# A change to a kernel

A Trainium2 kernel in raw Bass. Each change is traced through the code before it is run; then its result is given, and at the end why.

## The inputs

The reference program's inputs, by name, type and shape:

~~~text
L0_attn_hidden_states: float32 [2, 1024, 128]
L0_attn_in_proj_w: float32 [512, 128]
L0_attn_conv_w: float32 [256, 4]
L0_attn_conv_b: float32 [256]
L0_attn_out_proj_w: float32 [128, 256]
L0_attn_log_dt: float32 [256]
L0_attn_A_re: float32 [256, 16]
L0_attn_A_im: float32 [256, 16]
L0_attn_C_re: float32 [256, 16]
L0_attn_C_im: float32 [256, 16]
L0_attn_D_skip: float32 [256]
L0_ffn_wqkv: float32 [2, 128, 1536]
L0_ffn_q_scale: float32 [2, 64]
L0_ffn_k_scale: float32 [2, 64]
L0_ffn_wo: float32 [2, 512, 128]
L0_ffn_ln_g: float32 [2, 128]
L0_ffn_ln_b: float32 [2, 128]
L0_ffn_w1: float32 [2, 128, 682]
L0_ffn_b1: float32 [2, 682]
L0_ffn_w2: float32 [2, 341, 128]
L0_ffn_b2: float32 [2, 128]
~~~

## The kernel

This version passes the check below. Parts that the changes do not touch are left out, as marked.

~~~python
from contextlib import ExitStack
import numpy as np
import concourse.bass as bass
from concourse import mybir
F32 = mybir.dt.float32
BF16 = mybir.dt.bfloat16
ALU = mybir.AluOpType
ACT = mybir.ActivationFunctionType
AX = mybir.AxisListType
P = 128
B, N = 2, 1024
T = B * N
TILES = T // P
SEQ_TILES = N // P
CHUNK = 512
CHUNKS = T // CHUNK
D = 128
H, DH = 8, 64
INNER = H * DH
WIN = 64
DEPTH = 2
HID = D * 4 * 2 // 3
HB = [(f, min(P, HID - f)) for f in range(0, HID, P)]
EPS = 1e-5
MASKED = -1e38
C_ID, C_CEN, C_ONE, C_FLAG, C_W = 0, P, 2 * P, 3 * P, 3 * P + TILES
NPAR = 10
INITS = 8
DIN, NS = 2 * D, 16
GC = P // NS
GR = DIN // GC
TV = list(range(16)) + [16 * a for a in range(8)] + [16 * a + 1 for a in range(8)] + [P]
NTV = len(TV)
SEL = 2 * P - GC
POWER_STEPS = 20
AHEAD = 3
TRING = 8
ARENA = 37920
MIX_LOADS = 8
PI_A = 6.28125
PI_B = float(np.float32(np.round((2 * np.pi - PI_A) * 2 ** 20) / 2 ** 20))
PI_C = float(np.float32(2 * np.pi - PI_A - PI_B))
PI_IN = 3.1415925
MAGIC = 1.5 * 2 ** 23
T_BANKS = 2
def bc(ap, shape):
    return ap.to_broadcast(list(shape))
def build(nc, ins, kpad, out):
    with ExitStack() as ctx:
        def sb(name, shape, dt=F32):
            return ctx.enter_context(nc.sbuf_tensor(name, shape, dt))
        def sem(name):
            return ctx.enter_context(nc.semaphore(name))
        consts = sb("consts", [P, C_W])
        ident = consts[:, C_ID:C_ID + P]
        center = consts[:, C_CEN:C_CEN + P]
        ones = consts[:, C_ONE:C_ONE + P]
        flag = consts[:, C_FLAG:C_FLAG + TILES]
        ident_bf = sb("ident_bf", [P, P], BF16)
        masks = sb("masks", [P, TILES, P], BF16)
        par = sb("par", [P, NPAR])
        x_main = sb("x_main", [P, T])
        xa = sb("xa", [P, 1 + T])
        xb = sb("xb", [P, 1 + T])
        wqkv = sb("wqkv", [P, 3 * INNER])
        wo = sb("wo", [P, INNER // P, D])
        w1 = sb("w1", [P, 2 * HID])
        w2 = sb("w2", [P, len(HB), D])
        exp_half = sb("exp_half", [P, TILES])
        kT = sb("kT", [P, 4, 4, WIN])
        v = [sb(f"v{i}", [P, H, DH + 1]) for i in range(2)]
        vmix = [sb(f"vmix{i}", [P, H, DH + 1]) for i in range(2)]
        ssum = sb("ssum", [P, 2 * H])
        smax = sb("smax", [P, 2 * H])
        rn = sb("rn", [P, 2 * H])
        mx = sb("mx", [P, H])
        rsum = sb("rsum", [P, H])
        vare = sb("vare", [P, TILES])
        rstd = sb("rstd", [P, TILES])
        arena = sb("arena", [P, ARENA])
        def carver(at):
            def take(*shape):
                nonlocal at
                n = int(np.prod(shape))
                ap = arena[:, at:at + n]
                at += n
                assert at <= ARENA, at
                names = "abcde"[:len(shape)]
                if len(shape) > 1:
                    ap = ap.rearrange(f"p ({' '.join(names)}) -> p {' '.join(names)}",
                                      **{k: v_ for k, v_ in zip(names, shape)})
                return ap
            return take
        common = 2 * CHUNK + CHUNK
        ln = (par[:, 0:1], par[:, 1:2])
        take = carver(0)
        sqf = take(2, CHUNK)
        diag = take(4, P)
        raw_c = take(SEQ_TILES, 2, DH)
        raw_s = take(SEQ_TILES, 2, DH)
        qks = take(DEPTH, 2, DH)
        rot_a = take(DEPTH, TILES, 2, DH)
        rot_b = take(DEPTH, TILES, 2, DH)
        raw_m = take(2, P)
        hs = [take(P) for _ in range(2)]
        sq = [take(2 * INNER) for _ in range(2)]
        t12 = take(4, 2 * INNER)
        t1 = [t12[:, i, :] for i in range(2)]
        t2 = [t12[:, 2 + i, :] for i in range(2)]
        qkn = take(2 * INNER)
        qT = take(4, P)
        prob = take(2, 4, P)
        pT = take(2, 4, P)
        on = take(H, DH)
        oT = take(4, P)
        hsh = take(2, CHUNK)
        y = take(T)
        gel = take(2, CHUNK)
        hid = take(2, CHUNK)
        take = carver(common)
        v_t = take(2, GR, P)
        g_t = take(2, GR, P)
        xs = take(2, TILES, P)
# ... lines 124 to 145 left out
        kp = ipk.rearrange("p k h -> p (k h)")[:, 0:4 * P].rearrange("p (a t) -> p a t", a=2)
        pre = g_t[:, 1].rearrange("p g t -> p (g t)")
        grow, ph, kk = (t12.rearrange("p i c -> p (i c)")[:, i * GR * NTV:(i + 1) * GR * NTV] for i in range(3))
        kscr = kT.rearrange("p a b c -> p (a b c)")
        nca = cw.rearrange("p k h -> p (k h)")[:, 0:2 * GR * 8].rearrange("p (c g a) -> p c g a", c=2, g=GR)
        bank = [ctx.enter_context(nc.psum_tensor(f"bank{i}", [P, CHUNK], F32)) for i in range(8)]
        QK = [bank[0], bank[1]]
        SC = [bank[2], bank[3]]
        TB = [bank[4], bank[5]]
        OB = [bank[6], bank[7]]
        WO = bank[7][:, 384:512]
        s_const = sem("s_const")
        s_mask = sem("s_mask")
        s_raw = sem("s_raw")
        s_x = [sem(f"s_x{c}") for c in range(CHUNKS)]
        s_wa = sem("s_wa")
        s_wf = sem("s_wf")
        s_rot = sem("s_rot")
        s_init = sem("s_init")
        s_hs = sem("s_hs")
        s_qk = sem("s_qk")
        s_sq = sem("s_sq")
        s_t12 = sem("s_t12")
        s_ss = sem("s_ss")
        s_ssm = sem("s_ssm")
        s_rn = sem("s_rn")
        s_add = sem("s_add")
        s_qkn = sem("s_qkn")
        s_T = sem("s_T")
        s_Tf = sem("s_Tf")
        s_sc = sem("s_sc")
        s_mx = sem("s_mx")
        s_exp = sem("s_exp")
        s_pv = sem("s_pv")
        s_vm = sem("s_vm")
        s_rs = sem("s_rs")
        s_on = sem("s_on")
        s_wo = sem("s_wo")
        s_res = sem("s_res")
        s_hsh = sem("s_hsh")
        s_cen = sem("s_cen")
        s_csb = sem("s_csb")
        s_sqf = sem("s_sqf")
        s_var = sem("s_var")
        s_vare = sem("s_vare")
        s_rstd = sem("s_rstd")
# ... lines 192 to 238 left out
        s_op = sem("s_op")
        s_mix = sem("s_mix")
        s_out = sem("s_out")
        K_SLOT = {(0, 0): 0, (1, 0): 1, (1, 1): 2, (0, 1): 3}
        def xa_count(layers, m):
            return (layers + 2 * m + 1) * CHUNKS
        def t_before(s):
            if isinstance(s, int):
                return sum(len(t_names(r)) for r in range(s))
            return t_before(4) + 6 * (s - 4)
        def t_base(lx):
            return lx * (6 * TILES)
        def steps(eng, step):
            for s in range(4):
                step(s, s % 2)
            with eng.Fori(0, (TILES - 4) // 2) as i:
                step(2 * i + 4, 0)
                step(2 * i + 5, 1)
            for s in range(TILES, TILES + 4):
                step(s, s % 2)
        def past(s, lag):
            return not isinstance(s, int) or s >= lag
        def live(s, lag):
            return not isinstance(s, int) or 0 <= s - lag < TILES
        def t_names(s):
            lags = (("oT", 4), ("qT", 2), ("kT", 2), ("pT0", 3), ("pT1", 3), ("v", 1))
            return [n for n, lag in lags if live(s, lag)]
        def t_uses(s):
            even = t_before(s if isinstance(s, int) else 4) % 2
            return {n: (t_before(s) + j, (even + j) % 2) for j, n in enumerate(t_names(s))}
        def norm_banks(c, ways):
            return (bank[0], bank[1], bank[1]) if ways == 1 else (bank[c % 2], bank[2 + c % 2], bank[6 + c % 2])
        def norm_shift(dve, n, n_plain, c, src, ready):
            k = (n - n_plain) * CHUNKS + c
            if c > 1:
                dve.wait_ge(s_cen, n * CHUNKS + c - 1)
            first = int(c % (N // CHUNK) == 0)
            at = c * CHUNK + 1
            dve.wait_ge(*ready)
            dve.tensor_copy(hsh[0:64, c % 2, :], src[0:64, at:at + CHUNK])
            if first:
                dve.memset(hsh[64:128, c % 2, 0:1], 0.0)
            dve.tensor_copy(hsh[64:128, c % 2, first:CHUNK],
                            src[64:128, at - 1 + first:at - 1 + CHUNK]).then_inc(s_hsh, 1)
        def norm_center(pe, n, c, ways, rhs, ready):
            pe.wait_ge(*ready)
            if c >= ways:
                pe.wait_ge(s_csb, n * CHUNKS + c + 1 - ways)
            pe.matmul(norm_banks(c, ways)[0][:, :], center, rhs, start=True, stop=True).then_inc(s_cen, 1)
        def norm_square(act, n, c, ways, dst, off):
            k = n * CHUNKS + c
            src = norm_banks(c, ways)[0]
            act.wait_ge(s_cen, k + 1)
            if c > 1:
                act.wait_ge(s_var, k - 1)
            act.activation(sqf[:, c % 2, :], src[:, :], ACT.Square).then_inc(s_sqf, 1)
            act.activation(dst[:, off + c * CHUNK:off + (c + 1) * CHUNK], src[:, :], ACT.Copy).then_inc(s_csb, 1)
        def norm_var(pe, n, c, ways):
            k = n * CHUNKS + c
            pe.wait_ge(s_sqf, k + 1)
            if c >= ways:
                pe.wait_ge(s_yn if ways == 1 else s_vare, k + 1 - ways)
            for j in range(4):
                last = pe.matmul(norm_banks(c, ways)[2][:, j:j + 1], sqf[:, c % 2, j * P:(j + 1) * P],
                                 ones[:, 0:1], start=True, stop=True, skip_group_check=True)
            last.then_inc(s_var, 1)
        def norm_vare(dve, n, c, ways):
            dve.wait_ge(s_var, n * CHUNKS + c + 1)
            dve.tensor_scalar(vare[:, 4 * c:4 * c + 4], norm_banks(c, ways)[2][:, 0:4], 1.0 / D, EPS,
                              ALU.mult, ALU.add).then_inc(s_vare, 1)
        def norm_pow(pool, n, c):
            pool.wait_ge(s_vare, n * CHUNKS + c + 1)
            pool.tensor_tensor(rstd[:, 4 * c:4 * c + 4], vare[:, 4 * c:4 * c + 4], exp_half[:, 0:4],
                               ALU.pow).then_inc(s_rstd, 1)
        def norm_diag(dve, n, c):
            k = n * CHUNKS + c
            dve.wait_ge(s_rstd, k + 1)
            if c:
                dve.wait_ge(s_rb, k)
            dve.tensor_tensor(diag[:, :, :], bc(ident.unsqueeze(1), (P, 4, P)),
                              bc(rstd[:, 4 * c:4 * c + 4].unsqueeze(2), (P, 4, P)), ALU.mult).then_inc(s_diag, 1)
        def norm_spread(pe, n, c, ways):
            pe.wait_ge(s_diag, n * CHUNKS + c + 1)
            if c >= ways > 1:
                pe.wait_ge(s_yn, n * CHUNKS + c + 1 - ways)
            pe.matmul(norm_banks(c, ways)[1][:, :], ones, diag[:, :, :].rearrange("p a b -> p (a b)"),
                      start=True, stop=True).then_inc(s_rb, 1)
        def norm_scale(dve, n, c, ways, dst, off, gb):
            k = n * CHUNKS + c
            dve.wait_ge(s_rb, k + 1)
            dve.wait_ge(s_csb, k + 1)
            d = dst[:, off + c * CHUNK:off + (c + 1) * CHUNK]
            dve.tensor_tensor(d, d, norm_banks(c, ways)[1][:, :], ALU.mult).then_inc(s_yn, 1)
            dve.wait_ge(s_yn, k + 1)
            if gb is not None:
                dve.tensor_scalar(d, d, gb[0], gb[1], ALU.mult, ALU.add).then_inc(s_y, 1)
            else:
                dve.sem_inc(s_y, 1)
                dve.sem_inc(s_xa, 1)
        def norm_pe(pe, n, src, ready):
            for k in range(CHUNKS + 2):
                if k < CHUNKS:
                    norm_center(pe, n, k, 2, src[:, k * CHUNK:(k + 1) * CHUNK], ready(k))
                if 1 <= k <= CHUNKS:
                    norm_var(pe, n, k - 1, 2)
                if k >= 2:
                    norm_spread(pe, n, k - 2, 2)
        def norm_act(act, n, dst, off):
            for c in range(CHUNKS):
                norm_square(act, n, c, 2, dst, off)
        def norm_pool(pool, n, beside=None):
            for c in range(CHUNKS):
                norm_pow(pool, n, c)
                if beside is not None:
                    beside(c)
        def norm_dve(dve, n, dst, off, gb, beside=None):
            for k in range(CHUNKS + 1):
                if k < CHUNKS:
                    norm_vare(dve, n, k, 2)
                if k:
                    norm_diag(dve, n, k - 1)
                if k < CHUNKS and beside is not None:
                    beside(k)
                if k:
                    norm_scale(dve, n, k - 1, 2, dst, off, gb)
        def tail_chunk(s, lag=0):
            return s - lag - TILES if isinstance(s, int) and 0 <= s - lag - TILES < CHUNKS - 1 else None
        def attention_pe(pe, lx, n):
            pe.wait_ge(s_wa, (lx + 1) * 32)
            base, tb = lx * TILES, t_base(lx)
            def done(s, lag):
                return base + s - lag + 1
            def take(uses, name):
                n, b = uses[name]
                if not isinstance(n, int) or n >= T_BANKS:
                    pe.wait_ge(s_Tf, tb + n - 1)
                return TB[b]
            def add_masks(s):
                if past(s, 3):
                    pe.wait_ge(s_exp, done(s, 3))
                for r in range(2):
                    pe.matmul(SC[r][:, :], ident_bf[:, :], bc(masks[:, bass.ds(s - 2, 1), :], (P, 4, P)),
                              start=True, stop=False, skip_group_check=True)
            def step(s, p):
                uses = t_uses(s)
                c = tail_chunk(s)
                if c is not None:
                    if c == 0:
                        pe.wait_ge(s_sq, base + TILES)
                    norm_center(pe, n, c, 1, hsh[:, c % 2, :], (s_hsh, (lx * CHUNKS) + c + 1))
                if live(s, 0):
                    pe.wait_ge(s_hs, done(s, 0))
                    if past(s, 1):
                        pe.wait_ge(s_sq, done(s, 1))
                    for j in range(2):
                        pe.matmul(QK[j][:, :], hs[p], wqkv[:, j * INNER:(j + 1) * INNER],
                                  start=True, stop=True).then_inc(s_qk, 1)
                if live(s, 4):
                    pe.wait_ge(s_on, done(s, 4))
                    bk = take(uses, "oT")
                    for j in range(4):
                        last = pe.transpose(bk[:, j * P:(j + 1) * P],
                                            on[:, 2 * j:2 * j + 2, :].rearrange("p a b -> p (a b)"), ident)
                    last.then_inc(s_T, 1)
                if live(s, 2):
                    pe.wait_ge(s_qkn, done(s, 2))
                    bk = take(uses, "qT")
                    for j in range(4):
                        last = pe.transpose(bk[:, j * P:(j + 1) * P], qkn[:, j * P:(j + 1) * P], ident)
                    last.then_inc(s_T, 1)
                    if live(s, 3):
                        add_masks(s)
                    bk = take(uses, "kT")
                    for j in range(4):
                        last = pe.transpose(bk[:, j * P:(j + 1) * P], qkn[:, INNER + j * P:INNER + (j + 1) * P], ident)
                    last.then_inc(s_T, 1)
                def prob_t(r):
                    bk = take(uses, f"pT{r}")
                    for j in range(4):
                        last = pe.transpose(bk[:, j * P:(j + 1) * P], prob[:, r, j, :], ident)
                    last.then_inc(s_T, 1)
                if live(s, 3):
                    pe.wait_ge(s_exp, done(s, 3))
                    prob_t(0)
                if tail_chunk(s, 1) is not None:
                    norm_spread(pe, n, tail_chunk(s, 1), 1)
                if live(s, 4):
                    pe.wait_ge(s_Tf, tb + uses["oT"][0] + 1)
                    for j in range(4):
                        last = pe.matmul(WO, wo[:, j, :], oT[:, j, :], start=(j == 0), stop=(j == 3),
                                         skip_group_check=True)
                    last.then_inc(s_wo, 1)
                if live(s, 3):
                    prob_t(1)
                if c is not None:
                    norm_var(pe, n, c, 1)
                if live(s, 2):
                    if not live(s, 3):
                        pe.wait_ge(s_Tf, tb + uses["kT"][0] + 1)
                        add_masks(s)
                    for hb in range(4):
                        for w in range(2):
                            ka = K_SLOT[(p, 0)]
                            kb = K_SLOT[(p, 1)] if w else K_SLOT[(1 - p, 1)]
                            for r in range(2):
                                last = pe.matmul(
                                    SC[r][WIN * w:WIN * (w + 1), hb * P:(hb + 1) * P],
                                    qT[DH * r:DH * (r + 1), hb, WIN * w:WIN * (w + 1)],
                                    kT[DH * r:DH * (r + 1), hb, ka:kb + 1:kb - ka, :],
                                    start=False, stop=True, skip_group_check=True)
                    last.then_inc(s_sc, 1)
                if live(s, 1):
                    bk = take(uses, "v")
                    pe.matmul(bk[:, :], hs[1 - p], wqkv[:, 2 * INNER:3 * INNER],
                              start=True, stop=True).then_inc(s_T, 1)
                if live(s, 3):
                    pe.wait_ge(s_Tf, tb + uses["pT1"][0] + 1)
                    pe.wait_ge(s_vm, done(s, 3))
                    if past(s, 4):
                        pe.wait_ge(s_on, done(s, 4))
                        pe.wait_ge(s_res, done(s, 4))
                    q = 1 - p
                    for h in range(H):
                        for w, vv in ((0, vmix[q]), (1, v[q])):
                            last = pe.matmul(OB[h // 4][WIN * w:WIN * (w + 1), (h % 4) * 65:(h % 4 + 1) * 65],
                                             pT[:, h % 2, h // 2, WIN * w:WIN * (w + 1)], vv[:, h, :],
                                             start=True, stop=True, skip_group_check=True)
                    last.then_inc(s_pv, 1)
            steps(pe, step)
        def attention_act(act, lx, n):
            base, tb = lx * TILES, t_base(lx)
            def done(s, lag):
                return base + s - lag + 1
            def empty(uses, name, dst, pattern, **sizes):
                n, b = uses[name]
                act.wait_ge(s_T, tb + n + 1)
                act.activation(dst, TB[b][:, :].rearrange(pattern, **sizes), ACT.Copy).then_inc(s_Tf, 1)
            def step(s, p):
                uses = t_uses(s)
                if live(s, 4):
                    empty(uses, "oT", oT, "p (j c) -> p j c", j=4)
                if tail_chunk(s) is not None:
                    norm_square(act, n, tail_chunk(s), 1, y, 0)
                if live(s, 2):
                    empty(uses, "qT", qT, "p (j c) -> p j c", j=4)
                    a, c = K_SLOT[(p, 0)], K_SLOT[(p, 1)]
                    empty(uses, "kT", kT[:, :, a:c + 1:c - a, :], "p (j h c) -> p j h c", j=4, h=2)
                if live(s, 3):
                    for r in range(2):
                        empty(uses, f"pT{r}", pT[:, r, :, :], "p (j c) -> p j c", j=4)
                if live(s, 0):
                    if past(s, 2):
                        act.wait_ge(s_ss, done(s, 2))
                    for j in range(2):
                        act.wait_ge(s_t12, 2 * (base + s) + j + 1)
                        last = act.activation(sq[p][:, j * INNER:(j + 1) * INNER], QK[j][:, :], ACT.Square)
                    last.then_inc(s_sq, 1)
                if live(s, 2):
                    act.wait_ge(s_mx, done(s, 2))
                    for r in range(2):
                        for j in range(4):
                            last = act.activation(prob[:, r, j, :], SC[r][:, j * P:(j + 1) * P], ACT.Exp,
                                                  bias=mx[:, 4 * r + j:4 * r + j + 1])
                    last.then_inc(s_exp, 1)
                if live(s, 1):
                    if past(s, 3):
                        act.wait_ge(s_pv, done(s, 3))
                    if past(s, 2):
                        act.wait_ge(s_vm, done(s, 2))
                    empty(uses, "v", v[1 - p][:, :, 0:DH], "p (h c) -> p h c", h=H)
            steps(act, step)
        def attention_dve(dve, lx, l, n):
            base, tb = lx * TILES, t_base(lx)
            def done(s, lag):
                return base + s - lag + 1
            def stage(s, p):
                if past(s, 2):
                    dve.wait_ge(s_T, tb + t_before(s))
                dve.tensor_tensor(hs[p][64:128, 0:1], xa[64:128, bass.ds(s * P, 1)],
                                  flag[64:128, bass.ds(s, 1)], ALU.mult)
                dve.tensor_copy(hs[p][0:64, :], xa[0:64, bass.ds(s * P + 1, P)])
                dve.tensor_copy(hs[p][64:128, 1:P], xa[64:128, bass.ds(s * P + 1, P - 1)]).then_inc(s_hs, 1)
            def shift(c):
                norm_shift(dve, n, n - lx, c, xb, (s_res, base + (c + 1) * (CHUNK // P)))
            def step(s, p):
                c = tail_chunk(s)
                if c == 0:
                    shift(0)
                if live(s, 0):
                    stage(s, p)
                if live(s, 4):
                    dve.wait_ge(s_pv, done(s, 4))
                    for g in range(2):
                        ob = OB[g][:, 0:260].rearrange("p (h d) -> p h d", h=4)
                        last = dve.reciprocal(rsum[:, 4 * g:4 * g + 4].unsqueeze(2), ob[:, :, 64:65])
                    last.then_inc(s_rs, 1)
                    dve.wait_ge(s_rs, done(s, 4))
                    for g in range(2):
                        ob = OB[g][:, 0:260].rearrange("p (h d) -> p h d", h=4)
                        last = dve.tensor_tensor(on[:, 4 * g:4 * g + 4, :], ob[:, :, 0:64],
                                                 bc(rsum[:, 4 * g:4 * g + 4].unsqueeze(2), (P, 4, DH)), ALU.mult)
                    last.then_inc(s_on, 1)
                if live(s, 2):
                    dve.wait_ge(s_Tf, tb + t_before(s))
                    dve.tensor_copy(vmix[p][0:64, :, :], v[p][0:64, :, :])
                    dve.tensor_copy(vmix[p][64:128, :, :], v[1 - p][64:128, :, :]).then_inc(s_vm, 1)
                if live(s, 1):
                    dve.wait_ge(s_sq, done(s, 1))
                    dve.tensor_reduce(ssum[:, :], sq[1 - p].rearrange("p (h d) -> p h d", d=DH), AX.X,
                                      ALU.add).then_inc(s_ss, 1)
                if live(s, 0):
                    if past(s, 2):
                        dve.wait_ge(s_qkn, done(s, 2))
                    row = l * TILES + s
                    ta = rot_a.rearrange("p l t a d -> p (l t) a d")[:, bass.ds(row, 1), :, :]
                    tbb = rot_b.rearrange("p l t a d -> p (l t) a d")[:, bass.ds(row, 1), :, :]
                    for j in range(2):
                        dve.wait_ge(s_qk, 2 * (base + s) + j + 1)
                        src = QK[j][:, :].rearrange("p (h d) -> p h d", h=H)
                        o1 = t1[p][:, j * INNER:(j + 1) * INNER].rearrange("p (h d) -> p h d", h=H)
                        o2 = t2[p][:, j * INNER:(j + 1) * INNER].rearrange("p (h d) -> p h d", h=H)
                        dve.tensor_tensor(o1, src, bc(ta[:, :, j, :], (P, H, DH)), ALU.mult)
                        dve.tensor_tensor(o2[:, :, 0:32], src[:, :, 32:64], bc(tbb[:, :, j, 0:32], (P, H, 32)),
                                          ALU.mult)
                        dve.tensor_tensor(o2[:, :, 32:64], src[:, :, 0:32], bc(tbb[:, :, j, 32:64], (P, H, 32)),
# ... lines 564 to 575 left out
                if live(s, 4):
                    dve.wait_ge(s_wo, done(s, 4))
                    t = s - 4
                    dve.tensor_tensor(xb[:, bass.ds(t * P + 1, P)], xa[:, bass.ds(t * P + 1, P)], WO,
                                      ALU.add).then_inc(s_res, 1)
                if live(s, 2):
                    dve.wait_ge(s_sc, done(s, 2))
                    if past(s, 3):
                        dve.wait_ge(s_exp, done(s, 3))
                    for r in range(2):
                        last = dve.tensor_reduce(mx[:, 4 * r:4 * r + 4], SC[r][:, :].rearrange("p (h d) -> p h d", d=P),
# ... lines 587 to 593 left out
            def clip(s):
                dve.wait_ge(s_ss, done(s, 1))
                if past(s, 2):
                    dve.wait_ge(s_rn, done(s, 2))
                dve.tensor_scalar(smax[:, :], ssum[:, :], 1e-24, None, ALU.max).then_inc(s_ssm, 1)
            steps(dve, step)
        def attention_pool(pool, lx, n):
            base, tb = lx * TILES, t_base(lx)
            def done(s, lag):
                return base + s - lag + 1
            def step(s, p):
                if live(s, 1):
                    if past(s, 2):
                        pool.wait_ge(s_qkn, done(s, 2))
                    pool.wait_ge(s_ssm, done(s, 1))
                    pool.tensor_tensor(rn[:, :], smax[:, :], exp_half[:, :], ALU.pow).then_inc(s_rn, 1)
                    pool.wait_ge(s_rn, done(s, 1))
                    pool.wait_ge(s_add, done(s, 1))
                    if live(s, 2):
                        pool.wait_ge(s_T, tb + t_uses(s)["kT"][0] + 1)
                    pool.tensor_tensor(qkn.rearrange("p (h d) -> p h d", d=DH),
                                       t1[1 - p].rearrange("p (h d) -> p h d", d=DH),
                                       bc(rn[:, :].unsqueeze(2), (P, 2 * H, DH)), ALU.mult).then_inc(s_qkn, 1)
                if live(s, 0):
                    pool.wait_ge(s_t12, 2 * done(s, 0))
                    pool.tensor_tensor(t1[p], t1[p], t2[p], ALU.add).then_inc(s_add, 1)
                if tail_chunk(s) is not None:
                    norm_pow(pool, n, tail_chunk(s))
            steps(pool, step)
        FB = len(HB)
        LAST = CHUNKS - 1
        def up(u):
            return bank[2 + 2 * (u % 2)], bank[3 + 2 * (u % 2)]
        def ffn_pe(pe, lx, n, m):
            pe.wait_ge(s_wf, (lx + 1) * (16 * (FB + 2)))
            pe.wait_ge(s_exp, (lx + 1) * TILES)
            pe.wait_ge(s_Tf, t_base(lx + 1))
            pe.wait_ge(s_res, (lx + 1) * TILES)
            norm_center(pe, n, LAST, 1, hsh[:, LAST % 2, :], (s_hsh, (lx + 1) * CHUNKS))
            kb = lx * (CHUNKS * FB)
            def down(u):
                c, f = divmod(u, FB)
                _, w = HB[f]
                if f == 0:
                    if c > 1:
                        pe.wait_ge(s_xa, xa_count(lx, m) + c - 1)
                pe.wait_ge(s_hid, kb + u + 1)
                last = pe.matmul(bank[6 + c % 2][:, :], w2[0:w, f, :], hid[0:w, u % 2, :],
                                 start=(f == 0), stop=(f == FB - 1))
                last.then_inc(s_down, 1)
# ... lines 644 to 661 left out
        def ffn_act(act, lx, n):
            kb = lx * (CHUNKS * FB)
            norm_square(act, n, LAST, 1, y, 0)
            for u in range(CHUNKS * FB):
                c, f = divmod(u, FB)
                _, w = HB[f]
                act.wait_ge(s_ag, kb + u + 1)
                if u > 1:
                    act.wait_ge(s_hid, kb + u - 1)
                act.activation(gel[0:w, u % 2, :], up(u)[1][0:w, :], ACT.Gelu,
                               bias=par[0:w, 7 + f:8 + f]).then_inc(s_gel, 1)
        def ffn_dve(dve, lx, n, m):
            kb = lx * (CHUNKS * FB)
            norm_vare(dve, n, LAST, 1)
            def finish(c):
                dve.wait_ge(s_down, kb + (c + 1) * FB)
                sl = slice(1 + c * CHUNK, 1 + (c + 1) * CHUNK)
                dve.scalar_tensor_tensor(out=xa[:, sl], in0=bank[6 + c % 2][:, :], scalar=par[:, 2:3],
                                         in1=xb[:, sl], op0=ALU.add, op1=ALU.add).then_inc(s_xa, 1)
            for u in range(CHUNKS * FB):
                c, f = divmod(u, FB)
# ... lines 683 to 686 left out
                dve.scalar_tensor_tensor(out=hid[0:w, u % 2, :], in0=up(u)[0][0:w, :],
                                         scalar=par[0:w, 4 + f:5 + f], in1=gel[0:w, u % 2, :],
                                         op0=ALU.add, op1=ALU.mult).then_inc(s_hid, 1)
                if m == 0:
                    for i in range(2 * u, min(2 * u + 2, POWER_STEPS)):
# ... lines 692 to 729 left out
        def layer_norm_index(m, l):
            return 4 * m + 1 + l
        def outer(m):
            return 4 * m
        def main_ready(m):
            return lambda c: (s_x[c], 16) if m == 0 else (s_mix, c + 1)
        def masks_dve(dve):
            dve.tensor_copy(ident_bf[:, :], ident)
            for t in range(0, TILES, SEQ_TILES):
                dve.tensor_copy(masks[:, t, :], raw_m[:, 0, :])
                last = dve.tensor_copy(masks[:, t + 1:t + SEQ_TILES, :], bc(raw_m[:, 1:2, :], (P, SEQ_TILES - 1, P)))
            last.then_inc(s_mask, 1)
        def rotary(eng, m, part):
            eng.wait_ge(s_raw, 48 * (m + 1))
            l, half = divmod(part, B)
            t = slice(half * SEQ_TILES, (half + 1) * SEQ_TILES)
            for tab, raw, to, fro in ((rot_a, raw_c, slice(0, DH), slice(0, DH)),
                                      (rot_b, raw_s, slice(0, 32), slice(32, 64)),
                                      (rot_b, raw_s, slice(32, 64), slice(0, 32))):
                last = eng.tensor_tensor(tab[:, l, t, :, to], raw[:, :, :, to],
                                          bc(qks[:, l, :, fro].unsqueeze(1), (P, SEQ_TILES, 2, to.stop - to.start)),
                                         ALU.mult)
            last.then_inc(s_rot, 1)
        def macaron_pe(pe, m):
            norm_pe(pe, outer(m), x_main, main_ready(m))
            with pe.Fori(0, DEPTH) as l:
                lx = l + DEPTH * m
                attention_pe(pe, lx, layer_norm_index(m, l))
                ffn_pe(pe, lx, layer_norm_index(m, l), m)
        def macaron_act(act, m):
            norm_act(act, outer(m), xa, 1)
            if m == 0:
                act.wait_ge(s_mc, 16 * MIX_LOADS)
                act.activation(sm[:, 0, :], prm[:, 0, :], ACT.Exp).then_inc(s_dt, 1)
            with act.Fori(0, DEPTH) as l:
                lx = l + DEPTH * m
                attention_act(act, lx, layer_norm_index(m, l))
                ffn_act(act, lx, layer_norm_index(m, l))
        def macaron_dve(dve, m):
# ... lines 769 to 778 left out
            for c in range(CHUNKS):
                dve.wait_ge(s_xa, xa_count(DEPTH * (m + 1) - 1, m) + c + 1)
                xm = x_main[:, c * CHUNK:(c + 1) * CHUNK]
                dve.scalar_tensor_tensor(out=xm, in0=xa[:, 1 + c * CHUNK:1 + (c + 1) * CHUNK], scalar=0.5, in1=xm,
                                         op0=ALU.mult, op1=ALU.add).then_inc(s_mac, 1)
        def macaron_pool(pool, m):
            norm_pool(pool, outer(m), lambda c: rotary(pool, m, c - 1) if 0 < c < 3 else None)
            with pool.Fori(0, DEPTH) as l:
                lx = l + DEPTH * m
                pool.wait_ge(s_y, layer_norm_index(m, l) * CHUNKS)
                pool.wait_ge(s_xa, xa_count(lx, m))
                attention_pool(pool, lx, layer_norm_index(m, l))
                norm_pow(pool, layer_norm_index(m, l), LAST)
        NMIX = outer(0) + 3
        def outer_product(eng, link, out, scratch, a_, g0, groups, imag):
            shape = (P, groups, 8, 16)
            o4 = out.rearrange("p g (a b) -> p g a b", b=16)
            t4 = scratch[:, 0:groups * P].rearrange("p (g a b) -> p g a b", g=groups, b=16)
            left = lambda c: bc(a_[:, c, g0:g0 + groups, :].unsqueeze(3), shape)
            right = lambda c: bc(w_t[:, c, g0:g0 + groups, 0:16].unsqueeze(2), shape)
            eng.tensor_tensor(o4, left(0), right(1 if imag else 0), ALU.mult)
            link(eng.tensor_tensor(t4, left(1), right(0 if imag else 1), ALU.mult))
            return eng.tensor_tensor(o4, o4, t4, ALU.add if imag else ALU.subtract)
# ... lines 802 to 806 left out
            def x_to_tokens(n):
                blk, c = divmod(n, CHUNKS)
                pe.wait_ge(s_silu, n + 1)
                if n > 1:
                    pe.wait_ge(s_xe, n - 1)
                for j in range(4):
                    last = pe.transpose(bank[2 + n % 2][:, j * P:(j + 1) * P], xs[:, blk, 4 * c + j, :], ident)
                last.then_inc(s_xt, 1)
# ... lines 815 to 873 left out
            def to_tokens(q):
                pe.wait_ge(s_ye, q + 1)
                if q > 1:
                    pe.wait_ge(s_yl, q - 1)
                for j in range(4):
                    last = pe.transpose(bank[2 + q % 2][:, j * P:(j + 1) * P], tmp[:, q % 2, j * P:(j + 1) * P], ident)
                last.then_inc(s_yk, 1)
# ... lines 881 to 912 left out
            def project(c):
                pe.wait_ge(s_yz, 2 * c + 2)
                if c > 1:
                    pe.wait_ge(s_mix, c - 1)
                for blk in range(2):
                    last = pe.matmul(bank[4 + c % 2][:, :], opw[:, blk, :], yz[:, 2 * (c % 2) + blk, :],
                                     start=(blk == 0), stop=(blk == 1))
                last.then_inc(s_op, 1)
# ... lines 921 to 932 left out
        def mixer_act(act):
# ... lines 934 to 939 left out
            def silu(u):
                e, c = divmod(u, CHUNKS)
                act.wait_ge(s_in, u + 1)
                if e < 2:
                    act.activation(xs[:, e, 4 * c:4 * c + 4, ::-1], bank[u % 2][:, :].rearrange("p (t i) -> p t i", i=P),
                                   ACT.Silu, bias=chp[:, e:e + 1]).then_inc(s_silu, 1)
                else:
                    act.activation(zs[e - 2][:, c * CHUNK:(c + 1) * CHUNK], bank[u % 2][:, :],
                                   ACT.Silu).then_inc(s_silu, 1)
            def x_to_tokens(n):
                blk, c = divmod(n, CHUNKS)
                act.wait_ge(s_xt, n + 1)
                for a in range(2):
                    last = act.activation(
                        x_tok[:, blk * P // 2:(blk + 1) * P // 2, 3 * a, 4 * c:4 * c + 4].rearrange("p u t -> p t u"),
                        bank[2 + n % 2][:, :].rearrange("p (t u a) -> p t u a", t=4, a=2)[:, :, :, a], ACT.Copy)
                last.then_inc(s_xe, 1)
# ... lines 957 to 961 left out
            for n in range(2 * (GR // 4)):
                c, k = 1 - n // (GR // 4), n % (GR // 4)
                act.wait_ge(s_vt, n + 1)
                act.activation(v_t[:, c, 4 * k:4 * k + 4, :].rearrange("p g t -> p (g t)"), bank[n % 4][:, :],
                               ACT.Copy).then_inc(s_ve, 1)
            for u in range(2 * CHUNKS, 4 * CHUNKS):
                silu(u)
            def to_tokens(q):
                act.wait_ge(s_yk, q + 1)
                act.activation(ysb[:, 4 * q * GC:4 * (q + 1) * GC, :].rearrange("p h t -> p (h t)"),
                               bank[2 + q % 2][:, :], ACT.Copy).then_inc(s_yl, 1)
            for q in range(GR // 4):
                act.wait_ge(s_yg, q + 1)
                act.activation(tmp[:, q % 2, :], bank[4 + q % 4][:, :], ACT.Copy).then_inc(s_ye, 1)
                if q:
                    to_tokens(q - 1)
            to_tokens(GR // 4 - 1)
        def mixer_dve(dve):
            linked = [0]
            def link(ins):
                linked[0] += 1
                ins.then_inc(s_link, 1)
                dve.wait_ge(s_link, linked[0])
# ... lines 985 to 988 left out
            def tables(part):
                if part == 0:
                    tt(ipk, cw, bc(ipw[:, 0:DIN].unsqueeze(1), (P, 4, DIN)), ALU.mult).then_inc(s_ipk, 1)
                    dve.wait_ge(s_ipk, 1)
                    dve.wait_ge(s_mag, 1)
# ... lines 994 to 1039 left out
            link(dve.tensor_copy(kp[:, :, P - 1:2 * P - 1], bank[7][:, 0:2 * P].rearrange("p (a t) -> p a t", a=2)))
            tt(kp[:, :, P - 1:P], kp[:, :, P - 1:P], chp[:, 2:4].unsqueeze(2), ALU.add).then_inc(s_kp, 1)
            for n in range(2 * (GR // 4)):
                q, c = divmod(n, 2)
# ... lines 1044 to 1047 left out
                tt(t4, bank[4 + n % 2][:, :].rearrange("p (g h t) -> p g h t", g=4, h=GC),
                   bc(blockd.unsqueeze(1).unsqueeze(3), (P, 4, GC, TILES)), ALU.mult).then_inc(s_um, 1)
                dve.wait_ge(s_um, n + 1)
                dve.tensor_reduce(ust[:, c, 4 * q:4 * q + 4, :], t4.rearrange("p g h t -> p g t h"), AX.X,
                                  ALU.add).then_inc(s_ur, 1)
            dve.wait_ge(s_ur, 2 * (GR // 4))
            u5 = ust.rearrange("p c g (b j) -> p c g b j", b=B)
# ... lines 1055 to 1071 left out
            for q in range(GR // 4):
                if q > 1:
                    dve.wait_ge(s_yg, q - 1)
                for c in range(2):
                    tt(rbd[:, q % 2, c], bc(sh[:, c, 4 * q:4 * q + 4, :].unsqueeze(2), (P, 4, GC, TILES)),
                       bc(blockd.unsqueeze(1).unsqueeze(3), (P, 4, GC, TILES)), ALU.mult).then_inc(s_r, 1)
            def residual(c):
                dve.wait_ge(s_op, c + 1)
                xm = x_main[:, c * CHUNK:(c + 1) * CHUNK]
                tt(xm, xm, bank[4 + c % 2][:, :], ALU.add).then_inc(s_mix, 1)
            for n in range(2 * CHUNKS):
                c, blk = divmod(n, 2)
# ... lines 1084 to 1093 left out
            def link(ins):
                linked[0] += 1
                ins.then_inc(s_plink, 1)
                pool.wait_ge(s_plink, linked[0])
# ... lines 1098 to 1109 left out
        def mixer_sync(sp):
            sp.wait_ge(s_kp, 1)
            sp.dma_start(kpad.rearrange("(a p) t -> p a t", p=P), kp).then_inc(s_kd, 16)
            sp.wait_ge(s_kd, 16)
            for g in range(GR):
                if g >= TRING:
                    sp.wait_ge(s_tg, g - TRING + 1)
                elif g % 2 == 0:
                    sp.wait_ge(s_u, 2 * g + 4)
                src = bass.AP(tensor=kpad.tensor, offset=kpad.offset + g * GC * 2 * P, ap=[[1, P], [2 * P, GC], [1, P]])
                sp.dma_start(toep[g % TRING], src).then_inc(s_toep[g % TRING], 16)
# ... lines 1121 to 1128 left out
            def rotary_loads():
                sp.dma_start(raw_c, ins["rot_c"]).then_inc(s_raw, 16)
                sp.dma_start(raw_s, ins["rot_s"]).then_inc(s_raw, 16)
                sp.dma_start(qks, ins["qks"]).then_inc(s_raw, 16)
# ... lines 1133 to 1155 left out
                sp.dma_start(out[:, c * CHUNK:(c + 1) * CHUNK], x_main[:, c * CHUNK:(c + 1) * CHUNK]).then_inc(s_out, 16)
            sp.wait_ge(s_out, 16 * CHUNKS)
        @block.gpsimd
        def _(pool):
            pool.memset(exp_half[:, :], -0.5).then_inc(s_init, 1)
            pool.memset(xa[:, 0:1], 0.0).then_inc(s_init, 1)
            pool.memset(xb[:, 0:1], 0.0).then_inc(s_init, 1)
            pool.memset(kT[:, :, :, :], 0.0).then_inc(s_init, 1)
            for i in range(2):
                pool.memset(v[i][:, :, :], 1.0).then_inc(s_init, 1)
                pool.memset(vmix[i][:, :, :], 0.0).then_inc(s_init, 1)
            pool.wait_ge(s_init, INITS)
            pool.wait_ge(s_const, 32)
            macaron_pool(pool, 0)
            mixer_pool(pool)
            macaron_pool(pool, 1)
        @block.scalar
        def _(act):
            act.wait_ge(s_init, INITS)
            macaron_act(act, 0)
            mixer_act(act)
            macaron_act(act, 1)
        @block.vector
        def _(dve):
            dve.wait_ge(s_const, 32)
            masks_dve(dve)
            dve.wait_ge(s_init, INITS)
            macaron_dve(dve, 0)
            mixer_dve(dve)
            macaron_dve(dve, 1)
        @block.tensor
        def _(pe):
            pe.wait_ge(s_const, 32)
            pe.wait_ge(s_mask, 1)
            macaron_pe(pe, 0)
            mixer_pe(pe)
            macaron_pe(pe, 1)
def shape_constants():
# ... lines 1194 to 1216 left out
    c = np.stack([np.tile(cos * sc, 2) * qk_scale, np.tile(cos / sc, 2)], 1)
# ... lines 1218 to 1224 left out
def kernel(**inputs):
# ... lines 1226 to 1253 left out
    for name, arr in arrays.items():
        arr = np.ascontiguousarray(arr)
        feeds["in_" + name] = arr
        aps[name] = nc.dram_tensor("in_" + name, arr.shape, mybir.dt.from_np(arr.dtype), kind="ExternalInput").ap()
    out = nc.dram_tensor("out_x", (P, T), F32, kind="ExternalOutput").ap()
    kpad = nc.dram_tensor("kpad", (DIN, 2 * P), F32, kind="Internal").ap()
# ... lines 1260 to 1263 left out
~~~

## The check

Each version is built for the chip and then run in the instruction-level simulator with its race detector on. The run must end, and the outputs must be finite and agree with the reference within bounds. A version can fail by a data race, a semaphore race, a deadlock, NaN or inf, wrong values, a read of memory that it has not written, or a refusal by the build. The simulator fills memory that was never written with NaN and refuses most reads of bytes that still belong to an earlier tile.

## Change 1, to the kernel above

~~~diff
--- before.py
+++ after.py
@@ -42,6 +42,7 @@
 PI_C = float(np.float32(2 * np.pi - PI_A - PI_B))
 PI_IN = 3.1415925
 MAGIC = 1.5 * 2 ** 23
+T_USES = 5
 T_BANKS = 2
 def bc(ap, shape):
     return ap.to_broadcast(list(shape))
@@ -68,12 +69,13 @@
         w2 = sb("w2", [P, len(HB), D])
         exp_half = sb("exp_half", [P, TILES])
         kT = sb("kT", [P, 4, 4, WIN])
-        v = [sb(f"v{i}", [P, H, DH + 1]) for i in range(2)]
-        vmix = [sb(f"vmix{i}", [P, H, DH + 1]) for i in range(2)]
+        v = [sb(f"v{i}", [P, H, DH]) for i in range(2)]
+        vmix = [sb(f"vmix{i}", [P, H, DH]) for i in range(2)]
         ssum = sb("ssum", [P, 2 * H])
         smax = sb("smax", [P, 2 * H])
         rn = sb("rn", [P, 2 * H])
         mx = sb("mx", [P, H])
+        esum = sb("esum", [P, H])
         rsum = sb("rsum", [P, H])
         vare = sb("vare", [P, TILES])
         rstd = sb("rstd", [P, TILES])
@@ -111,7 +113,6 @@
         qT = take(4, P)
         prob = take(2, 4, P)
         pT = take(2, 4, P)
-        on = take(H, DH)
         oT = take(4, P)
         hsh = take(2, CHUNK)
         y = take(T)
@@ -152,8 +153,8 @@
         QK = [bank[0], bank[1]]
         SC = [bank[2], bank[3]]
         TB = [bank[4], bank[5]]
-        OB = [bank[6], bank[7]]
-        WO = bank[7][:, 384:512]
+        OB = bank[6]
+        WO = bank[7][:, 0:P]
         s_const = sem("s_const")
         s_mask = sem("s_mask")
         s_raw = sem("s_raw")
@@ -179,7 +180,8 @@
         s_pv = sem("s_pv")
         s_vm = sem("s_vm")
         s_rs = sem("s_rs")
-        s_on = sem("s_on")
+        s_pn = sem("s_pn")
+        s_oT = sem("s_oT")
         s_wo = sem("s_wo")
         s_res = sem("s_res")
         s_hsh = sem("s_hsh")
@@ -245,9 +247,9 @@
         def t_before(s):
             if isinstance(s, int):
                 return sum(len(t_names(r)) for r in range(s))
-            return t_before(4) + 6 * (s - 4)
+            return t_before(4) + T_USES * (s - 4)
         def t_base(lx):
-            return lx * (6 * TILES)
+            return lx * (T_USES * TILES)
         def steps(eng, step):
             for s in range(4):
                 step(s, s % 2)
@@ -261,11 +263,11 @@
         def live(s, lag):
             return not isinstance(s, int) or 0 <= s - lag < TILES
         def t_names(s):
-            lags = (("oT", 4), ("qT", 2), ("kT", 2), ("pT0", 3), ("pT1", 3), ("v", 1))
+            lags = (("qT", 2), ("kT", 2), ("pT0", 3), ("pT1", 3), ("v", 1))
             return [n for n, lag in lags if live(s, lag)]
-        def t_uses(s):
-            even = t_before(s if isinstance(s, int) else 4) % 2
-            return {n: (t_before(s) + j, (even + j) % 2) for j, n in enumerate(t_names(s))}
+        def t_uses(s, p):
+            first = t_before(s) if isinstance(s, int) else t_before(4 + p)
+            return {n: (t_before(s) + j, (first + j) % T_BANKS) for j, n in enumerate(t_names(s))}
         def norm_banks(c, ways):
             return (bank[0], bank[1], bank[1]) if ways == 1 else (bank[c % 2], bank[2 + c % 2], bank[6 + c % 2])
         def norm_shift(dve, n, n_plain, c, src, ready):
@@ -380,7 +382,7 @@
                     pe.matmul(SC[r][:, :], ident_bf[:, :], bc(masks[:, bass.ds(s - 2, 1), :], (P, 4, P)),
                               start=True, stop=False, skip_group_check=True)
             def step(s, p):
-                uses = t_uses(s)
+                uses = t_uses(s, p)
                 c = tail_chunk(s)
                 if c is not None:
                     if c == 0:
@@ -393,13 +395,6 @@
                     for j in range(2):
                         pe.matmul(QK[j][:, :], hs[p], wqkv[:, j * INNER:(j + 1) * INNER],
                                   start=True, stop=True).then_inc(s_qk, 1)
-                if live(s, 4):
-                    pe.wait_ge(s_on, done(s, 4))
-                    bk = take(uses, "oT")
-                    for j in range(4):
-                        last = pe.transpose(bk[:, j * P:(j + 1) * P],
-                                            on[:, 2 * j:2 * j + 2, :].rearrange("p a b -> p (a b)"), ident)
-                    last.then_inc(s_T, 1)
                 if live(s, 2):
                     pe.wait_ge(s_qkn, done(s, 2))
                     bk = take(uses, "qT")
@@ -417,18 +412,20 @@
                     for j in range(4):
                         last = pe.transpose(bk[:, j * P:(j + 1) * P], prob[:, r, j, :], ident)
                     last.then_inc(s_T, 1)
-                if live(s, 3):
-                    pe.wait_ge(s_exp, done(s, 3))
-                    prob_t(0)
-                if tail_chunk(s, 1) is not None:
-                    norm_spread(pe, n, tail_chunk(s, 1), 1)
                 if live(s, 4):
-                    pe.wait_ge(s_Tf, tb + uses["oT"][0] + 1)
+                    if not live(s, 2):
+                        pe.wait_ge(s_res, done(s, 5))
+                    pe.wait_ge(s_oT, done(s, 4))
                     for j in range(4):
                         last = pe.matmul(WO, wo[:, j, :], oT[:, j, :], start=(j == 0), stop=(j == 3),
                                          skip_group_check=True)
                     last.then_inc(s_wo, 1)
+                if tail_chunk(s, 1) is not None:
+                    norm_spread(pe, n, tail_chunk(s, 1), 1)
                 if live(s, 3):
+                    pe.wait_ge(s_pn, 2 * done(s, 3) - 1)
+                    prob_t(0)
+                    pe.wait_ge(s_pn, 2 * done(s, 3))
                     prob_t(1)
                 if c is not None:
                     norm_var(pe, n, c, 1)
@@ -455,14 +452,14 @@
                     pe.wait_ge(s_Tf, tb + uses["pT1"][0] + 1)
                     pe.wait_ge(s_vm, done(s, 3))
                     if past(s, 4):
-                        pe.wait_ge(s_on, done(s, 4))
-                        pe.wait_ge(s_res, done(s, 4))
+                        pe.wait_ge(s_oT, done(s, 4))
                     q = 1 - p
-                    for h in range(H):
+                    for j in range(4):
                         for w, vv in ((0, vmix[q]), (1, v[q])):
-                            last = pe.matmul(OB[h // 4][WIN * w:WIN * (w + 1), (h % 4) * 65:(h % 4 + 1) * 65],
-                                             pT[:, h % 2, h // 2, WIN * w:WIN * (w + 1)], vv[:, h, :],
-                                             start=True, stop=True, skip_group_check=True)
+                            for r in range(2):
+                                last = pe.matmul(OB[DH * r:DH * (r + 1), j * P + WIN * w:j * P + WIN * (w + 1)],
+                                                 vv[:, 2 * j + r, :], pT[:, r, j, WIN * w:WIN * (w + 1)],
+                                                 start=True, stop=True, skip_group_check=True)
                     last.then_inc(s_pv, 1)
             steps(pe, step)
         def attention_act(act, lx, n):
@@ -474,9 +471,10 @@
                 act.wait_ge(s_T, tb + n + 1)
                 act.activation(dst, TB[b][:, :].rearrange(pattern, **sizes), ACT.Copy).then_inc(s_Tf, 1)
             def step(s, p):
-                uses = t_uses(s)
+                uses = t_uses(s, p)
                 if live(s, 4):
-                    empty(uses, "oT", oT, "p (j c) -> p j c", j=4)
+                    act.wait_ge(s_pv, done(s, 4))
+                    act.activation(oT, OB[:, :].rearrange("p (j c) -> p j c", j=4), ACT.Copy).then_inc(s_oT, 1)
                 if tail_chunk(s) is not None:
                     norm_square(act, n, tail_chunk(s), 1, y, 0)
                 if live(s, 2):
@@ -498,14 +496,15 @@
                     for r in range(2):
                         for j in range(4):
                             last = act.activation(prob[:, r, j, :], SC[r][:, j * P:(j + 1) * P], ACT.Exp,
-                                                  bias=mx[:, 4 * r + j:4 * r + j + 1])
+                                                  bias=mx[:, 4 * r + j:4 * r + j + 1],
+                                                  accum_out=esum[:, 4 * r + j:4 * r + j + 1])
                     last.then_inc(s_exp, 1)
                 if live(s, 1):
                     if past(s, 3):
                         act.wait_ge(s_pv, done(s, 3))
                     if past(s, 2):
                         act.wait_ge(s_vm, done(s, 2))
-                    empty(uses, "v", v[1 - p][:, :, 0:DH], "p (h c) -> p h c", h=H)
+                    empty(uses, "v", v[1 - p][:, :, :], "p (h c) -> p h c", h=H)
             steps(act, step)
         def attention_dve(dve, lx, l, n):
             base, tb = lx * TILES, t_base(lx)
@@ -526,26 +525,22 @@
                     shift(0)
                 if live(s, 0):
                     stage(s, p)
-                if live(s, 4):
-                    dve.wait_ge(s_pv, done(s, 4))
-                    for g in range(2):
-                        ob = OB[g][:, 0:260].rearrange("p (h d) -> p h d", h=4)
-                        last = dve.reciprocal(rsum[:, 4 * g:4 * g + 4].unsqueeze(2), ob[:, :, 64:65])
-                    last.then_inc(s_rs, 1)
-                    dve.wait_ge(s_rs, done(s, 4))
-                    for g in range(2):
-                        ob = OB[g][:, 0:260].rearrange("p (h d) -> p h d", h=4)
-                        last = dve.tensor_tensor(on[:, 4 * g:4 * g + 4, :], ob[:, :, 0:64],
-                                                 bc(rsum[:, 4 * g:4 * g + 4].unsqueeze(2), (P, 4, DH)), ALU.mult)
-                    last.then_inc(s_on, 1)
+                if live(s, 1):
+                    dve.wait_ge(s_sq, done(s, 1))
+                    dve.tensor_reduce(ssum[:, :], sq[1 - p].rearrange("p (h d) -> p h d", d=DH), AX.X,
+                                      ALU.add).then_inc(s_ss, 1)
+                if live(s, 3):
+                    dve.wait_ge(s_exp, done(s, 3))
+                    dve.reciprocal(rsum[:, :], esum[:, :]).then_inc(s_rs, 1)
+                    dve.wait_ge(s_rs, done(s, 3))
+                    for r in range(2):
+                        dve.tensor_tensor(prob[:, r, :, :], prob[:, r, :, :],
+                                          bc(rsum[:, 4 * r:4 * r + 4].unsqueeze(2), (P, 4, P)),
+                                          ALU.mult).then_inc(s_pn, 1)
                 if live(s, 2):
                     dve.wait_ge(s_Tf, tb + t_before(s))
                     dve.tensor_copy(vmix[p][0:64, :, :], v[p][0:64, :, :])
                     dve.tensor_copy(vmix[p][64:128, :, :], v[1 - p][64:128, :, :]).then_inc(s_vm, 1)
-                if live(s, 1):
-                    dve.wait_ge(s_sq, done(s, 1))
-                    dve.tensor_reduce(ssum[:, :], sq[1 - p].rearrange("p (h d) -> p h d", d=DH), AX.X,
-                                      ALU.add).then_inc(s_ss, 1)
                 if live(s, 0):
                     if past(s, 2):
                         dve.wait_ge(s_qkn, done(s, 2))
@@ -610,7 +605,7 @@
                     pool.wait_ge(s_rn, done(s, 1))
                     pool.wait_ge(s_add, done(s, 1))
                     if live(s, 2):
-                        pool.wait_ge(s_T, tb + t_uses(s)["kT"][0] + 1)
+                        pool.wait_ge(s_T, tb + t_uses(s, p)["kT"][0] + 1)
                     pool.tensor_tensor(qkn.rearrange("p (h d) -> p h d", d=DH),
                                        t1[1 - p].rearrange("p (h d) -> p h d", d=DH),
                                        bc(rn[:, :].unsqueeze(2), (P, 2 * H, DH)), ALU.mult).then_inc(s_qkn, 1)
@@ -1162,7 +1157,7 @@
             pool.memset(xb[:, 0:1], 0.0).then_inc(s_init, 1)
             pool.memset(kT[:, :, :, :], 0.0).then_inc(s_init, 1)
             for i in range(2):
-                pool.memset(v[i][:, :, :], 1.0).then_inc(s_init, 1)
+                pool.memset(v[i][:, :, :], 0.0).then_inc(s_init, 1)
                 pool.memset(vmix[i][:, :, :], 0.0).then_inc(s_init, 1)
             pool.wait_ge(s_init, INITS)
             pool.wait_ge(s_const, 32)
~~~

### Trace

1. Hunks in order.
 - T_USES=5 is added. v and vmix lose the 65th column; esum [P,8] is new; `on` leaves the arena.
 - OB becomes bank 6 and WO becomes bank 7 columns 0:128. s_on gives way to s_pn and s_oT.
 - t_before, t_base, t_names and t_uses count five uses.
 - PE: the oT transposes go; WO waits on s_oT (and s_res in the tail); the spread moves; prob_t waits on s_pn; PV is turned round and drops its s_res wait.
 - ACT: oT is copied from OB, Exp gains accum_out, and v is copied whole.
 - DVE: the pv/rsum/on block goes. The ssum reduce moves up, and reciprocal plus an in-place scaling of prob are added.
 - Pool: t_uses takes p; v is memset to 0.

2. Do the TB counts agree? Uses per step: s=0:0, s=1:1 (v), s=2:3, s=3:5, so t_before(4)=9. Steps 4..15 give 60, so t_before(16)=69. Then s=16:5, s=17:4, s=18:2, s=19:0, a total of 80 = 5*16 = t_base(1). Bank parity: at s=2i+4 the first use is 9+10i, odd, and t_before(4)=9 is odd. At s=2i+5 it is 14+10i, even, and t_before(5)=14. Each layer starts at a multiple of 80, so at bank 0. PE issues qT, kT, pT0, pT1, v, and ACT empties in that order. ffn_pe waits s_Tf for `t_base(lx + 1)`, which is reached exactly.

3. Are the values preserved? Exp row [query, 128 keys] for (r,j) sums into esum column 4r+j, and `rsum[:, 4 * r:4 * r + 4]` scales prob[:, r, 0..3]. The old ones column summed the same 128 probabilities. PV now gives out = v_h.T @ pT, [64 dims, 64 queries], at partitions 64r and columns 128j+64w, for head 2j+r. The old transpose of on[:, 2j:2j+2] put head 2j+r at partition 64r too, so wo[:, j] matches. Window 0 takes vmix and window 1 takes v, as before.

4. Is the PV matmul legal? K=128, M=64, N=64; output starts at partition 0 or 64; all of OB is 512 fp32, one bank. Each matmul has start=True and is a group alone, so cleared has_written bits harm nothing: the Trainium skill's PSUM page says first_mm clears bits, not data. accum_out on ScalarE is a stated accumulator output; esum is fp32 in SBUF.

5. Who orders bank 6? ACT at step s waits s_pv done(s,4), then copies OB to oT. PE's PV for tile s-3 waits `s_oT, done(s, 4)`. At s=3 there is no earlier tile in the layer; the previous layer's readers precede through s_xa and the residual chain, though the Pool and DVE entry waits are partly left out. oT overwrite: PV(s-4), issued in step s-1 after the WO matmuls of tile s-5, completes first. MATMULs complete in program order on TensorE, so s_pv covers them.

6. Who orders WO in bank 7? The wait on s_res before PV is gone. WO for tile s-4 must follow the DVE read of tile s-5. For s=18, `s_res, done(s, 5)` = base+14 covers tile 13; for s=19 it covers tile 14. For s=5..17, add_masks comes first in step s and waits s_exp done(s,3), the Exp of tile s-3. That Exp waited s_mx from DVE step s-1, whose reduce comes after the residual add of tile s-5 in the same step. At s=5: exp tile 2, mx in step 4, residual of tile 0 earlier in step 4. At s=17: exp tile 14, mx in step 16, residual of tile 12 before it. VectorE's queue is strict FIFO. Closed without an explicit s_res wait.

7. The removed DVE wait `s_pv, done(s, 4)` also stood before the vmix overwrite. vmix[p] held tile s-4, read by PV in step s-1. DVE still waits s_Tf ≥ tb+t_before(s), which includes the v copy of step s-1. ACT before that copy waited s_pv done(s-1,3) = base+s-3 = done(s,4). At s=4: s_Tf ≥ 9, and ACT in step 3 waited s_pv base+1. At s=17: 74 uses, with v live in step 16. Closed.

8. prob in three engines: ACT writes tile s-2 in step s. DVE in step s+1 waits s_exp and scales in place; PE waits s_pn 2*done-1 and 2*done, then transposes; ACT empties pT0 and pT1 (s_T) before the next Exp. Each half increments s_pn once, in order from one engine, so tile 0 gives 1 and 2. esum is rewritten only after those empties, so after s_rs and s_pn. rsum is read only after `dve.wait_ge(s_rs, done(s, 3))`, which answers the same-engine read-after-write warning. Its next overwrite follows s_exp, which followed the previous transposes.

9. Does the moved ssum reduce collide? ssum's reader is clip(s-1) on DVE, before it in program order; the reduce's wait on s_sq done(s,1) covers that read if clip(s-1) comes before DVE's second s_t12 increment of step s-1, for which ACT's second square of step s-1 waited. The exact call site of clip is left out. Its reader waits s_ss. sq[1-p] is guarded by s_sq, and ACT's rewrite by s_ss done(s,2).

10. Can the engines lock? Step s: DVE stage needs PE through v of s-1; reduce and scaling need ACT step s-1; vmix needs ACT's last copy of s-1. None needs PE or ACT of step s. PE WO needs ACT's first op of step s, which needs PV of s-1. prob_t needs DVE scaling, ahead of DVE's waits on s_qk, s_wo and s_sc. ACT pT copies need PE; its squares and Exp follow.
 Tail: norm_spread now precedes prob_t(0) and follows WO. The s_diag it needs depends on vare of chunk c-1, whose norm_var was in PE step s-1. DVE's diag lines are left out, but the printed DVE head waits only on earlier steps, and s_wo is now met sooner.

11. hs reuse: stage waits s_T tb+t_before(s), covering the v matmul of s-1. Pool's qkn overwrite waits for kT use+1, with kT at the new index. Both match step 2.

12. Memory: dropping `on` moves oT, hsh, y, gel and hid down 512 words. Mixer carving is partly left out, and nothing printed aliases `on`. v starts at 0 and is read at s=2 (v[1], partitions 64:128), written by memset under s_init; eight increments still match INITS. The new zeros are finite.

13. No fault found. The riskiest accesses are the WO rewrite in bank 7, closed by add_masks' `pe.wait_ge(s_exp, done(s, 3))`, and the vmix overwrite, closed by the s_Tf wait. The remaining risk lies in the unseen tail and arena lines. The forecast is that the version passes.

Verdict before the run: it passes the check (chance of passing: 82 in 100).

### Result

The version passed the check.

## Why change 1 passed

A near version failed with a data race:

~~~text
PsumBankConflict: PSUM bank conflict (core 0): PE WRITE(bank7) and the earlier DVE READ(bank7) both use PSUM bank 7, partitions 0-31, and nothing orders them: the earlier instruction is DVE instruction #343 and engine PE is only synchronized with DVE instructions through #340.
Prior Instruction I-2368 : DVE TensorTensor wait:S[s_wo]>=R[DVE_tmp_2292] out=[dt.float32@xb_set+1793:[[2049, 128], [1, 128]]] in=[dt.float32@xa_set+1793:[[2049, 128], [1, 128]], dt.float32@bank7_set:[[512, 128], [1, 128]]] op=AluOpType.add  update:S[s_res]++1
[cut]
~~~

From that version to this one:

~~~diff
--- before.py
+++ after.py
@@ -414,4 +414,6 @@
                     last.then_inc(s_T, 1)
                 if live(s, 4):
+                    if not live(s, 2):
+                        pe.wait_ge(s_res, done(s, 5))
                     pe.wait_ge(s_oT, done(s, 4))
                     for j in range(4):
~~~

The easiest break was WO in bank 7. PE rewrites it at step s for tile s-4, and DVE must first have read tile s-5. In the passing kernel PE had `pe.wait_ge(s_res, done(s, 4))` before the preceding step's PV, and `pe.wait_ge(s_on, done(s, 4))`, whose DVE increment follows that residual add. The change removes both.

For steps 5 to 17, `add_masks` still waits `s_exp` for tile s-3. That Exp needed `s_mx` from DVE step s-1, where the max follows the residual add of tile s-5. At steps 18 and 19 `live(s, 2)` is false, so no masks are added; `pe.wait_ge(s_res, done(s, 5))` orders them, needing base+14 and base+15.

The near version lacks just that wait. Its message names the DVE add at `xb_set+1793` = 14*128+1, the tile 14 residual reading bank 7. The only printed PE write of bank 7 left in attention after it is the WO matmul of tile 15 at step 19 (likely the pair; the message gives the bank only). `s_oT` tracks PE and ACT, not this DVE read. The rule comes from the message and the PSUM page of the Trainium skill: two engines on one bank and quadrant must be ordered.

On a chip. No chip run of this version is shown, and a pass in the simulator leaves that open.

The trace in hindsight. The forecast was right. Step 6 decided it: it split steps 5 to 17 from 18 and 19, and gave base+14 for s=18, which recounts correctly. Step 13 names only `add_masks` for the WO rewrite and omits the tail wait that step 6 had found and the near version lacks. Steps 9, 10 and 12 leaned on left-out lines (the call of `clip`, the `norm_diag` calls, the mixer carving), and step 5 on entry waits it called partly left out. The pass settles those for the simulator.

To carry over. When a wait is dropped because another wait orders the same PSUM bank indirectly, check the pipeline's last steps, where the instruction carrying the indirect wait may no longer be issued.
